# A change to a kernel

A Trainium2 kernel in raw Bass. Each change is traced through the code before it is run; then its result is given, and at the end why.

## The inputs

The reference program's inputs, by name, type and shape:

~~~text
L0_attn_a_x: float32 [2, 512, 256]
L0_attn_a_w_qkv: float32 [5120, 256]
L0_attn_a_w_o: float32 [256, 2048]
L0_attn_a_q_norm_w: float32 [128]
L0_attn_a_q_norm_b: float32 [128]
L0_attn_a_k_norm_w: float32 [128]
L0_attn_a_k_norm_b: float32 [128]
L0_attn_b_Wq: bfloat16 [256, 256]
L0_attn_b_bq: bfloat16 [256]
L0_attn_b_Wk: bfloat16 [256, 64]
L0_attn_b_bk: bfloat16 [64]
L0_attn_b_Wv: bfloat16 [256, 64]
L0_attn_b_bv: bfloat16 [64]
L0_attn_b_Wo: bfloat16 [256, 256]
L0_ffn_router_w: float32 [64, 256]
L0_ffn_router_bias: float32 [64]
L0_ffn_gate_w: float32 [64, 64, 256]
L0_ffn_up_w: float32 [64, 64, 256]
L0_ffn_down_w: float32 [64, 256, 64]
L0_ffn_sh_gate_w: float32 [2, 256, 256]
L0_ffn_sh_up_w: float32 [2, 256, 256]
L0_ffn_sh_down_w: float32 [2, 256, 256]
~~~

## The kernel

This version passes the check below. Parts that the changes do not touch are left out, as marked.

~~~python
from contextlib import ExitStack
import numpy as np
import concourse.bass as bass
from concourse import mybir
F32 = mybir.dt.float32
BF16 = mybir.dt.bfloat16
U32 = mybir.dt.uint32
ACT = mybir.ActivationFunctionType
ALU = mybir.AluOpType
AX = mybir.AxisListType.X
ds = bass.ds
P = 128
B, S, D = 2, 512, 256
N = B * S
NT = N // P
ST = S // P
KT = D // P
LN_EPS, HEAD_EPS = 1e-5, 1e-6
H, KV, HD = 16, 4, 128
REP = H // KV
QC, KC = REP * HD, HD
COLS = QC + 2 * KC
LAG = REP + 1
# ... lines 24 to 27 left out
BCOLS = QK + BKV * BD
SPLITS = 8
QUADS = B * BKV
# ... lines 31 to 39 left out
FT = SF // P
FAR = 4096.0
HUGE = 3e38
SCORE_AT = [2 * S - P, 2 * S, S, 0]
TURNED_AT = [0, S, 2 * S, 2 * S - P]
WIDE = 2 * S + 2 * P
IN_BANK = [[3], [2, 0], [1]]
NB = len(IN_BANK)
def program(nc, t, out):
    with ExitStack() as ctx:
        def sb(name, shape, dt=F32, stack=ctx):
            return stack.enter_context(nc.sbuf_tensor(name, shape, dt))
        def sem(name):
            return ctx.enter_context(nc.semaphore(name))
        ps = ctx.enter_context(nc.psum_tensor("ps", [P, 8, 512], F32))
        wide = ps[:, 4:7, :].rearrange("p a b -> p (a b)")
        x = sb("x_res", [P, NT, D])
        xn = sb("xn", [P, NT, D])
        xnT = sb("xnT", [P, KT, N])
        ident = sb("ident", [P, P])
        identb = sb("identb", [P, P], BF16)
        maskb = sb("maskb", [P, S], BF16)
        half = sb("half", [P, 8])
        ln_st = sb("ln_st", [P, NT, 6])
        ln_mv = sb("ln_mv", [P, NT, 2])
        ln_ve = sb("ln_ve", [P, NT])
        ln_rs = sb("ln_rs", [P, NT])
        in_a = ExitStack()
        sums = sb("sums", [P, 2, ST], F32, in_a)
        negmax = sb("negmax", [P, 2, ST], F32, in_a)
        rinv = sb("rinv", [P, ST], F32, in_a)
        wo = sb("w_o", [P, H, D], F32, in_a)
        oT = sb("oT", [P, H, B, S], F32, in_a)
        wq = sb("w_qkv_a", [P, 2, KT, COLS], F32, in_a)
        wg = sb("w_gate", [P, KT, QC], F32, in_a)
        cosf = sb("cosf", [P, ST, HD], F32, in_a)
        sinf = sb("sinf", [P, ST, HD], F32, in_a)
        nvec = sb("nvec", [P, 4, HD], F32, in_a)
        rotA = sb("rotA", [P, 2, ST, HD], F32, in_a)
        rotB = sb("rotB", [P, 2, ST, HD], F32, in_a)
        biasT = sb("biasT", [P, 2, S], F32, in_a)
        nq = sb("nq", [P, REP + 1, HD], F32, in_a)
        ma = sb("ma", [P, REP + 1, HD], F32, in_a)
        mb = sb("mb", [P, REP + 1, HD], F32, in_a)
        hst = sb("hst", [P, REP + 1, 6], F32, in_a)
        hmv = sb("hmv", [P, REP + 1, 2], F32, in_a)
        hve = sb("hve", [P, REP + 1], F32, in_a)
        hneg = sb("hneg", [P, REP + 1], F32, in_a)
        hgo = sb("hgo", [P, 1], F32, in_a)
        hrs = sb("hrs", [P, REP + 1], F32, in_a)
        hnm = sb("hnm", [P, REP + 1], F32, in_a)
# ... lines 91 to 97 stand in the diff
        low = ExitStack()
        lg = sb("lg", [P, NT, E], F32, low)
        lb = sb("lb", [P, NT, E], F32, low)
        ex = sb("ex", [P, NT, E], F32, low)
# ... lines 102 to 130 left out
        hup = xg[:].rearrange("p g d -> p (g d)").rearrange("p (c s) -> p c s", s=S)
        low.close()
        low = ExitStack()
        bqkv = sb("b_qkv_rows", [P, B, BKV * (BREP + 1), ST, BD], F32, low)
# ... lines 135 to 138 left out
        bqkT = sb("b_qkT", [P, 3, BREP + 1, S], BF16, low)
# ... lines 140 to 143 left out
        bo = sb("b_o", [P, 2, S], F32, low)
        low.close()
        boN = xnT[:].rearrange("p k n -> p (k n)").rearrange("p (b n c) -> p b n c", b=B, n=ST)
        boT = xn[:].rearrange("p n d -> p (n d)").rearrange("p (b k s) -> p b k s", b=B, k=KT)
# ... lines 148 to 151 left out
        bmxT = at_wd[:, RING * WIDE:RING * WIDE + S].bitcast(BF16).rearrange("p (a s) -> p a s", a=2)
# ... lines 153 to 172 left out
        y_dram = nc.dram_tensor("y_rows", [SLOTS, D], F32).ap()
        ld_x = [sem(f"ld_x{i}") for i in range(2)]
        ld_id = sem("ld_id")
        ld_mask = sem("ld_mask")
# ... lines 177 to 182 stand in the diff
        half_ready = sem("half_ready")
        ln_stats = sem("ln_stats")
        ln_aggr = sem("ln_aggr")
        ln_var = sem("ln_var")
        ln_rstd = sem("ln_rstd")
        xn_ready = sem("xn_ready")
        xn_turned = sem("xn_turned")
# ... lines 190 to 196 stand in the diff
        kv_mm = sem("kv_mm")
        gate_mm = sem("gate_mm")
        gate_done = sem("gate_done")
        v_done = sem("v_done")
# ... lines 201 to 208 left out
        qk_turned = sem("qk_turned")
        qkT_done = sem("qkT_done")
# ... lines 211 to 218 left out
        oT_done = sem("oT_done")
# ... lines 220 to 289 left out
        b_rinv = sem("b_rinv")
        b_bn = sem("b_bn")
        b_ot = sem("b_ot")
        b_oc = sem("b_oc")
# ... lines 294 to 299 stand in the diff
        SMALL_HEADS = QUADS * BREP
        OUT_STEPS = (29, 30, 31, 33)
        small = ps[:, 0:NB, :].rearrange("p a b -> p (a b)")
        heads20 = lambda v: v.rearrange("p (h d) -> p h d", d=BD)
        NQ = BREP * ST
        def parts_of(slot):
# ... lines 306 to 311 stand in the diff
        def first_bank(r):
            return 4 if r < LAG and r % 2 == 1 else 0
        def group_of(r, i):
            return r // 8 if i is None else i + r // 8
        def over_tiles(v, swapped=False):
            v = v.rearrange("p (a b) -> p a b", a=2)
# ... lines 318 to 324 stand in the diff
        def _(sp):
            sp.dma_start(x[:, 0:ST, :], t["x"][0].rearrange("(n p) d -> p n d", p=P)).then_inc(ld_x[0], 16)
            sp.dma_start(ident[:], t["ident"]).then_inc(ld_id, 16)
            sp.dma_start(wq[:, 0], t["w_qkv"][0]).then_inc(ld_wq[0], 16)
            sp.dma_start(nvec[:], t["nvec"]).then_inc(ld_const, 16)
            sp.dma_start(cosf[:], t["cosf"]).then_inc(ld_const, 16)
            sp.dma_start(sinf[:], t["sinf"]).then_inc(ld_const, 16)
            sp.dma_start(x[:, ST:NT, :], t["x"][1].rearrange("(n p) d -> p n d", p=P)).then_inc(ld_x[1], 16)
            sp.dma_start(identb[:], t["identb"]).then_inc(ld_mask, 16)
            sp.dma_start(maskb[:], t["maskb"]).then_inc(ld_mask, 16)
            for g in range(KV):
                if g >= 2:
# ... lines 337 to 350 stand in the diff
                sp.dma_start(tile[:], t[name]).then_inc(ld_sh, 16)
            sp.dma_start(wgu[:], t["w_gateup"]).then_inc(ld_gu, 16)
            sp.wait_ge(wo_mm, NT)
            sp.dma_start(wd[:], t["w_down"]).then_inc(ld_dn, 16)
            for tile, name in ((bb, "b_bias"), (bcos, "b_cos"), (bsin, "b_sin"), (pick, "b_pick")):
                sp.dma_start(tile[:], t[name]).then_inc(ld_b, 16)
            def experts(l):
                sp.wait_ge(xn_ready, (2 * l + 2) * NT)
                if l > 0:
                    for g in range(GROUPS):
                        sp.wait_ge(xg_in[g], l * 16)
                sp.dma_start(xn_dram.rearrange("(n p) d -> p n d", p=P), xn[:]).then_inc(xn_out, 16)
                for g in range(GROUPS):
                    sp.wait_ge(yg_done, l * GROUPS + g + 1)
                    sp.dma_start(y_dram[g * P:(g + 1) * P, :], yg[:, g % 2]).then_inc(y_out[g % 2], 16)
            experts(0)
            sp.wait_ge(b_pv, QUADS)
            sp.dma_start(wd[:], t["w_down"]).then_inc(ld_dn, 16)
            experts(1)
            for n in range(0, NT, 2):
                sp.wait_ge(x_added, 3 * NT + n + 2)
                sp.dma_start(out.rearrange("b (n p) d -> p (b n) d", p=P)[:, n:n + 2], x[:, n:n + 2]).then_inc(stored, 16)
            sp.wait_ge(stored, NT // 2 * 16)
        @block.gpsimd
        def _(pool):
            pool.memset(half[:], -0.5).then_inc(half_ready, 1)
            pool.wait_ge(half_ready, 1)
            def ln_power(r, b):
# ... lines 379 to 386 stand in the diff
                    if r >= 1:
                        pool.wait_ge(norm_done, s * (REP + 1))
# ... lines 389 to 400 stand in the diff
                pool.memset(bv[:, :, :, BD:BD + 1], 1.0).then_inc(bv_zero, 1)
                pool.memset(bv[:, :, :, BD + 1:], 0.0).then_inc(bv_zero, 1)
                pool.memset(bz[:], 0.0).then_inc(bv_zero, 1)
                def by_cos(Q):
# ... lines 405 to 409 left out
                    pool.tensor_tensor(bt1[:, Q % 2].rearrange("p (h c) -> p h c", h=BREP + 1), rows.rearrange("p h n d -> p h (n d)"),
                                       bcos[:].unsqueeze(1).broadcast_to([P, BREP + 1, ST * BD]), ALU.mult).then_inc(b_t1, 1)
                    return rows
                def by_sin(Q, rows):
                    turned = lambda v: v.rearrange("p h n (u d) -> p (h n) u d", u=2)
                    pool.tensor_tensor(bt2[:, Q % 2].rearrange("p (h u d) -> p h u d", u=2, d=BD // 2), turned(rows)[:, :, ::-1],
                                       turned(bsin[:]), ALU.mult).then_inc(b_t2, 1)
                def rotated(Q):
                    pool.wait_ge(b_t1, Q + 1)
                    pool.wait_ge(b_t2, Q)
                    pool.tensor_tensor(bt1[:, Q % 2], bt1[:, Q % 2], bt2[:, Q % 2], ALU.add).then_inc(b_rot, 1)
# ... lines 421 to 434 left out
                def masked(u):
                    for c, at in enumerate((0, TURNED_AT[3])):
                        pool.wait_ge(b_exp, NB * u + 2 + c)
                        v = bP[:, u % RING, at:at + 2 * S] if c == 0 else bP[:, u % RING, at:at + 2 * P]
# ... lines 439 to 458 left out
            def experts(l):
                def hidden(c):
                    pool.wait_ge(sh_act, l * 8 + c + 1)
                    pool.wait_ge(sh_up, l * EARLY + c + 1)
                    at = hsh[:, c % FT, (c // FT) * S:(c // FT + 1) * S]
                    pool.tensor_tensor(at, at, hup[:, c], ALU.mult).then_inc(sh_h, 1)
                for b in range(B):
                    ln_power(2 * l + 1, b)
# ... lines 467 to 483 left out
                for n in range(NT):
# ... lines 485 to 491 left out
                    if l == 0 and n >= NT - 2:
                        ln_power(2, n - (NT - 2))
# ... lines 494 to 496 left out
        @block.scalar
        def _(act):
            def xnT_copies(r, some=range(NT // 2)):
# ... lines 500 to 507 stand in the diff
                    if r >= 2:
                        act.wait_ge(rope_done, s - 1)
                    bank = first_bank(r - 1)
                    for h in range(REP + 1):
# ... lines 512 to 522 stand in the diff
                        act.wait_ge(p_turned, s - LAG)
                    for bank, tiles in enumerate(IN_BANK):
                        act.wait_ge(max_done, (s - LAG) * NB + bank + 1)
                        for i4 in tiles:
                            at = SCORE_AT[i4]
                            op = nc.scalar.activation(probs[:, at:at + (i4 + 1) * P], wide[:, at:at + (i4 + 1) * P],
                                                      ACT.Exp, bias=negmax[:, kp, i4:i4 + 1], scale=-1.0,
                                                      accum_out=sums[:, kp, i4:i4 + 1])
                        op.then_inc(exp_done, 1)
                if 1 <= r <= TILES:
                    act.wait_ge(kv_mm, s)
                    if r >= LAG + 1:
                        act.wait_ge(pv_mm, s - LAG)
                    nc.scalar.copy(vA[:, ((r - 1) // ST) % 2, (r - 1) % ST],
                                   ps[:, first_bank(r - 1) + 1, KC:2 * KC]).then_inc(v_done, 1)
                if r == 1:
# ... lines 539 to 544 stand in the diff
                        nc.scalar.copy(pT[:, a:b], wide[:, a:b]).then_inc(pT_done, 1)
            steps(act, step)
            def small_heads():
                def rows_out(c):
# ... lines 549 to 575 left out
                xnT_copies(2, (0, 1))
# ... lines 577 to 579 left out
                xnT_copies(2, (2, 3))
# ... lines 581 to 589 left out
                def exponentials(u):
                    if u >= RING:
                        act.wait_ge(b_pv, (u - RING) // BREP + 1)
                    for bank, (a, w) in enumerate(((0, S), (S, S), (2 * S, 2 * P))):
                        act.wait_ge(b_ks, NB * u + bank + 1)
                        nc.scalar.activation(bP[:, u % RING, a:a + w], wide[:, a:a + w], ACT.Exp, scale=SMALL_SCALE).then_inc(b_exp, 1)
# ... lines 596 to 603 left out
                for s in range(SMALL_HEADS + AGO):
# ... lines 605 to 607 left out
                    if h == 0 and Q >= 1 and Q <= QUADS:
# ... lines 609 to 611 left out
                        nc.scalar.copy(bmxT[:, (Q - 1) % 2], ps[:, 7, 0:S // 2].bitcast(BF16)).then_inc(b_mxT, 1)
# ... lines 613 to 621 left out
            def experts(l):
                xnT_copies(2 * l + 1)
                act.wait_ge(shifted, l + 1)
                nc.scalar.activation(ex[:], lg[:], ACT.Exp).then_inc(ex_done, 1)
                def hidden_act(c):
                    act.wait_ge(sh_mm, (l * 8 + c + 1) * 2 - 1)
                    nc.scalar.activation(hsh[:, c % FT, (c // FT) * S:(c // FT + 1) * S], ps[:, c % 2, :],
# ... lines 629 to 657 left out
        def _(dve):
            def masked_maximum(dst, scores, i4):
                return dve.tensor_tensor_reduce(out=scores, in0=scores, in1=maskb[:, S - (i4 + 1) * P:], scale=-1.0, scalar=HUGE,
                                                op0=ALU.add, op1=ALU.min, accum_out=dst)
            def ln_tile(r, n):
                if r > 0:
                    dve.wait_ge(x_added, (r - 1) * NT + n + 1)
                dve.bn_stats(ln_st[:, n], x[:, n]).then_inc(ln_stats, 1)
            def ln_moments(r, b):
                for n in range(b * ST, (b + 1) * ST):
                    dve.wait_ge(ln_stats, r * NT + n + 1)
                    dve.bn_aggr(ln_mv[:, n], ln_st[:, n]).then_inc(ln_aggr, 1)
                dve.wait_ge(ln_aggr, r * NT + (b + 1) * ST)
                at = slice(b * ST, (b + 1) * ST)
                dve.tensor_scalar(ln_ve[:, at], ln_mv[:, at, 1], LN_EPS, None, ALU.add).then_inc(ln_var, 1)
            def ln_apply(r, b):
                dve.wait_ge(ln_rstd, 2 * r + b + 1)
                for n in range(b * ST, (b + 1) * ST):
                    dve.tensor_scalar(xn[:, n], x[:, n], ln_mv[:, n, 0:1], ln_rs[:, n:n + 1], ALU.subtract,
                                      ALU.mult).then_inc(xn_ready, 1)
            def ln_behind(r, n):
                ln_tile(r, n)
                if n % ST == ST - 1:
# ... lines 681 to 705 stand in the diff
                dve.tensor_tensor(x[:, n], x[:, n], ps[:, OUT_BANK[n % len(OUT_BANK)], 0:D], ALU.add).then_inc(x_added, 1)
                ln_behind(1, n)
            def step(s, r, i=None):
                J = REP + 1
                def rotated():
# ... lines 711 to 716 left out
                    dve.tensor_tensor(plain(mb[:, 0:REP]), swapped(nq[:, 0:REP]),
                                      plain(rotB[:, 0, n:n + 1]).broadcast_to([P, REP, 2, HD // 2]), ALU.mult).then_inc(rotB_done, 1)
                    dve.tensor_tensor(plain(mb[:, REP:J]), swapped(nq[:, REP:J]), plain(rotB[:, 1, n:n + 1]),
                                      ALU.mult).then_inc(rotB_done, 1)
                    if r >= 2:
                        dve.wait_ge(rope_done, s - 1)
                    dve.tensor_tensor(ma[:, 0:REP], nq[:, 0:REP], rotA[:, 0, n:n + 1].broadcast_to([P, REP, HD]),
                                      ALU.mult).then_inc(rotA_done, 1)
                    dve.tensor_tensor(ma[:, REP], nq[:, REP], rotA[:, 1, n], ALU.mult).then_inc(rotA_done, 1)
                    dve.wait_ge(rotA_done, s * 2)
                    dve.wait_ge(rotB_done, s * 2)
                    dve.tensor_tensor(mb[:], ma[:], mb[:], ALU.add).then_inc(rope_done, 1)
                def query_moments():
# ... lines 730 to 732 left out
                    for h in range(REP):
                        dve.bn_stats(hst[:, h], ps[:, first_bank(r), h * HD:(h + 1) * HD]).then_inc(st_step, 1)
                def turned():
                    m = r - 1
                    st, n = (m // ST) % 2, m % ST
                    if r == 1:
                        dve.wait_ge(tab_ready, 2)
                    dve.wait_ge(qk_turned, s)
                    dve.tensor_tensor(kT[:, st, n * P:(n + 1) * P], ps[:, 2, 0:P], biasT[:, 1, n * P:(n + 1) * P],
                                      ALU.add).then_inc(qkT_done, 1)
                    dve.tensor_tensor(qT[:, st, :, n * P:(n + 1) * P], ps[:, 3, :].rearrange("p (h q) -> p h q", h=REP),
                                      biasT[:, 0:1, n * P:(n + 1) * P].broadcast_to([P, REP, P]), ALU.add).then_inc(qkT_done, 1)
                def key_moments():
                    dve.wait_ge(kv_mm, s + 1)
                    dve.bn_stats(hst[:, REP], ps[:, first_bank(r) + 1, 0:HD]).then_inc(st_step, 1)
# ... lines 748 to 752 left out
                    if 1 <= r < LAG:
                        dve.wait_ge(head_rs, s)
                    dve.tensor_scalar(hve[:], hmv[:, :, 1], HEAD_EPS, None, ALU.add).then_inc(st_done, 1)
                    dve.tensor_scalar(hneg[:], hmv[:, :, 0], -1.0, None, ALU.mult).then_inc(st_done, 1)
# ... lines 757 to 764 stand in the diff
                if LAG <= r < LAST - 1:
                    kp = (r - LAG) % 2
                    for bank, tiles in enumerate(IN_BANK):
                        dve.wait_ge(s_mm, (s - LAG) * NB + bank + 1)
                        for i4 in tiles:
                            at = SCORE_AT[i4]
                            op = masked_maximum(negmax[:, kp, i4:i4 + 1], wide[:, at:at + (i4 + 1) * P], i4)
                        op.then_inc(max_done, 1)
                if LAG <= r <= TILES:
                    rotated()
                if LAG <= r < LAST - 1:
# ... lines 776 to 780 left out
                    for i4 in range(ST):
                        at = SCORE_AT[i4]
                        dve.tensor_scalar(probs[:, at:at + (i4 + 1) * P], probs[:, at:at + (i4 + 1) * P],
                                          rinv[:, i4:i4 + 1], 0.5, ALU.mult, ALU.mult).then_inc(p_normed, 1)
                if r >= LAG + 1:
# ... lines 786 to 795 stand in the diff
                if LAG <= r <= TILES:
                    turned()
                if LAG <= r < TILES:
                    query_moments()
                if LAG <= r < TILES:
# ... lines 801 to 804 left out
            def small_heads():
# ... lines 806 to 808 left out
                dve.tensor_tensor(bt2[:, 0].rearrange("p (h u d) -> p h u d", u=2, d=BD // 2), turned(bqkv[:, 0, 0:BREP + 1])[:, :, ::-1],
                                  turned(bsin[:]), ALU.mult).then_inc(first_t2, 1)
                dve.wait_ge(b_t1, 1)
                dve.wait_ge(first_t2, 1)
                dve.tensor_tensor(bt1[:, 0], bt1[:, 0], bt2[:, 0], ALU.add).then_inc(first_rot, 1)
# ... lines 814 to 825 left out
                def maxima(s):
# ... lines 827 to 829 left out
                    for bank, tiles in enumerate(IN_BANK):
                        dve.wait_ge(b_s, NB * s + bank + 1)
                        for i4 in tiles:
                            at = SCORE_AT[i4]
                            op = masked_maximum(bneg[:, Q % 2, i4, h:h + 1], small[:, at:at + (i4 + 1) * P], i4)
# ... lines 835 to 851 left out
                def turned_out(Q, unit, bank):
# ... lines 853 to 856 left out
                    dve.tensor_copy(bqkT[:, Q % 3, a:b].rearrange("p h s -> p (h s)"),
                                    ps[:, bank, :].bitcast(BF16)[:, 0:(b - a) * S]).then_inc(b_qkT, 1)
                def normed(Q):
# ... lines 860 to 866 left out
                    dve.tensor_tensor(boN[:, b, :, g * BREP * BD:(g + 1) * BREP * BD].rearrange("p n (h d) -> p n h d", d=BD),
                                      rows[:, :, 0:BD].rearrange("p (n h) d -> p n h d", n=ST),
                                      brinv[:].rearrange("p (n h) -> p n h", n=ST).unsqueeze(3).broadcast_to([P, ST, BREP, BD]),
                                      ALU.mult).then_inc(b_bn, 1)
                def add_small(b, c, bank):
                    dve.wait_ge(b_wo, b * 2 + c + 1)
                    at = b * ST + 2 * c
                    dve.tensor_tensor(x[:, at:at + 2], x[:, at:at + 2], ps[:, bank, :].rearrange("p (n d) -> p n d", n=2),
                                      ALU.add).then_inc(x_added, 2)
                    for n in range(at, at + 2):
                        ln_tile(3, n)
# ... lines 878 to 891 left out
                ln_moments(3, 0)
# ... lines 893 to 895 left out
                ln_moments(3, 1)
                dve.wait_ge(b_wo, 2 * B)
                for b in range(B):
                    ln_apply(3, b)
            def experts(l):
# ... lines 901 to 913 left out
                link(dve.tensor_tensor(lb[:], bank, rbias[:].unsqueeze(1).broadcast_to([P, NT, E]), ALU.add))
# ... lines 915 to 927 left out
                link(dve.tensor_tensor(prod[:, 0:2], hot[:, 0:2], hot[:, 2:4], ALU.add))
                linked()
                dve.tensor_tensor(chosen[:], prod[:, 0], prod[:, 1], ALU.add).then_inc(chosen_done, 1)
                dve.wait_ge(ex_done, l + 1)
                link(dve.tensor_reduce(rz[:, 0], ex[:], AX, ALU.add))
# ... lines 933 to 935 left out
                link(dve.tensor_tensor(ex[:], ex[:], over_e(rz[:, 1]), ALU.mult))
# ... lines 937 to 939 left out
                dve.scalar_tensor_tensor(out=count[:], in0=chosen[:], scalar=-FAR, in1=ahead, op0=ALU.mult,
                                         op1=ALU.add).then_inc(counted, 1)
# ... lines 942 to 951 left out
                dve.scalar_tensor_tensor(out=token_of[:], in0=found[:, :, 0], scalar=float(P), in1=found_row[:],
                                         op0=ALU.mult, op1=ALU.add).then_inc(tokens_ready, 1)
                for it in range(1, GROUPS + 3):
                    if it <= GROUPS:
# ... lines 956 to 959 left out
                        for c in range(2):
                            dve.scalar_tensor_tensor(out=hg[:, g % 2, c], in0=gact[:, g % 2], scalar=parity[:, c:c + 1],
                                                     in1=ps[:, 2 + g % 2, F:2 * F], op0=ALU.mult, op1=ALU.mult).then_inc(hg_done, 1)
# ... lines 963 to 969 left out
                    if it <= 4 * TOPK:
                        linked()
                        if piece == 0:
                            link(dve.tensor_tensor(prod[:, j], hot[:, j], ex[:], ALU.mult))
                        elif piece == 1:
                            link(dve.tensor_reduce(score[:, j], prod[:, j], AX, ALU.add))
                        elif piece == 2:
                            link(dve.tensor_tensor(prod[:, j], hot[:, j], ahead, ALU.mult))
                        else:
                            link(dve.tensor_reduce(place[:, j], prod[:, j], AX, ALU.add))
                    elif it == 4 * TOPK + 1:
# ... lines 981 to 983 left out
                        link(dve.tensor_reduce(rz[:, 0], score[:].rearrange("p j n -> p n j"), AX, ALU.add))
                        linked()
                        dve.scalar_tensor_tensor(out=slot_of[:], in0=expert[:], scalar=float(CAP), in1=slot[:],
                                                 op0=ALU.mult, op1=ALU.add).then_inc(slots_ready, 1)
                        link(dve.reciprocal(rz[:, 1], rz[:, 0]))
                        link(dve.tensor_tensor(score[:], score[:], kept[:], ALU.mult))
                        linked()
                        link(dve.tensor_tensor(share[:], score[:], rz[:, 1].unsqueeze(1).broadcast_to([P, TOPK, NT]), ALU.mult))
                linked()
                assert done == (l + 1) * ROUTE, done
                for n in range(NT):
                    dve.wait_ge(sd_mm, l * NT + n + 1)
                    dve.tensor_tensor(x[:, n], x[:, n], ps[:, 4 + n % 4, 0:D], ALU.add).then_inc(sd_add, 1)
                    dve.wait_ge(rows_in[n % 2], (l * NT // 2 + n // 2 + 1) * TOPK * 16)
                    dve.wait_ge(sd_add, l * NT + n + 1)
                    for j in range(TOPK):
                        if j > 0:
                            dve.wait_ge(mixed, (l * NT + n) * (TOPK - 1) + j)
                        dve.scalar_tensor_tensor(out=x[:, n], in0=gath[:, n % 2, j], scalar=share[:, j, n:n + 1],
                                                 in1=x[:, n], op0=ALU.mult, op1=ALU.add) \
                            .then_inc(mixed if j < TOPK - 1 else x_added, 1)
                    if EARLY + n < 8:
# ... lines 1006 to 1008 left out
                        at = hsh[:, c % FT, (c // FT) * S:(c // FT + 1) * S]
                        dve.tensor_tensor(at, at, ps[:, 2 + c % 2, :], ALU.mult).then_inc(sh_late, 1)
# ... lines 1011 to 1015 left out
        @block.tensor
        def _(pe):
            def turn_xn(r, b):
                for n in range(b * ST, (b + 1) * ST):
# ... lines 1020 to 1026 stand in the diff
            pe.wait_ge(xnT_ready, ST // 2)
            def turn_tables():
                pe.wait_ge(tab_step, 2)
                for c in range(2):
                    for n in range(ST):
                        mm = pe.transpose(ps[:, 6 + c, n * P:(n + 1) * P], bias_part[c][0][:, n], ident[:])
                    mm.then_inc(tab_turned, 1)
            def project(dst, s, r, i, a, b):
                st, n = (r // ST) % 2, r % ST
                col = st * S + n * P
                for k in range(KT):
                    if i is None:
                        w = wq[:, (r // 8) % 2, k, a:b]
                    else:
                        w = wq[:, ds((i + r // 8) % 2, 1), k, a:b].rearrange("p a b -> p (a b)")
                    mm = pe.matmul(dst, xnT[:, k, col:col + P], w, start=(k == 0), stop=(k == KT - 1))
                return mm
            def project_out(n):
                if n == 0:
                    pe.wait_ge(ld_wo, 16)
                    pe.wait_ge(oT_done, HEADS - REP)
                if n == ST:
                    pe.wait_ge(oT_done, HEADS)
                if n >= len(OUT_BANK):
                    pe.wait_ge(x_added, n - len(OUT_BANK) + 1)
                for h in range(H):
# ... lines 1053 to 1058 stand in the diff
                    project_out(ST - 1)
                if LAG <= r < LAST - 1:
                    k = r - LAG
                    st, h = (k // REP) % 2, k % REP
                    if h == 0:
# ... lines 1064 to 1069 stand in the diff
                        for i4 in tiles:
                            at = SCORE_AT[i4]
                            mm = pe.matmul(wide[:, at:at + (i4 + 1) * P], qT[:, st, h, i4 * P:(i4 + 1) * P],
                                           kT[:, st, 0:(i4 + 1) * P], start=True, stop=True)
                        mm.then_inc(s_mm, 1)
                if r >= LAG + 1:
                    st = ((r - LAG - 1) // REP) % 2
                    pe.wait_ge(pT_done, (s - LAG) * 3)
                    if r > TILES:
                        pe.wait_ge(v_done, TILES)
                    if r >= LAG + 2:
                        pe.wait_ge(oT_done, s - LAG - 1)
                    for j in range(ST):
                        mm = pe.matmul(ps[:, 7, j * P:S], vA[:, st, j], pT[:, TURNED_AT[j]:TURNED_AT[j] + S - j * P],
                                       start=(j == 0), stop=(j == ST - 1))
                    mm.then_inc(pv_mm, 1)
                if LAST - ST <= r < LAST - 1:
                    project_out(r - (LAST - ST))
                def turn_last():
# ... lines 1089 to 1096 stand in the diff
                def project_queries(s, r):
                    if r % 8 == 0:
                        g = group_of(r, i)
                        if i is None:
# ... lines 1101 to 1109 left out
                def project_keys(s, r):
                    if r >= LAG:
                        pe.wait_ge(v_done, s)
                    elif r >= 2:
# ... lines 1114 to 1128 stand in the diff
                    if r < TILES:
                        project_queries(s, r)
                    if r <= TILES:
                        turn_last()
                    if r < TILES:
                        project_keys(s, r)
                if LAG <= r < LAST - 1:
                    pe.wait_ge(p_normed, (s - LAG + 1) * ST)
                    for i4 in range(ST):
                        for j in range(i4 + 1):
                            src = SCORE_AT[i4] + j * P
# ... lines 1140 to 1158 stand in the diff
            for b in range(B):
                turn_xn(1, b)
            def small_heads():
                def project_small(b):
                    for n in range(b * ST, (b + 1) * ST):
                        pe.matmul(ps[:, n, 0:BCOLS], ones[:], bb[:], start=True, stop=False)
                        for k in range(KT):
                            mm = pe.matmul(ps[:, n, 0:BCOLS], xnT[:, k, n * P:(n + 1) * P], wb[:, k],
                                           start=False, stop=(k == KT - 1))
                        mm.then_inc(b_mm, 1)
                def turn_unit(Q, unit, bank):
# ... lines 1170 to 1174 left out
                    for c, h in enumerate(((BREP,), (0, 1), (2, 3))[unit]):
# ... lines 1176 to 1179 left out
                turn_xn(2, 0)
                pe.wait_ge(xnT_ready, 2 * NT // 2 + ST // 2)
# ... lines 1182 to 1184 left out
                turn_xn(2, 1)
                pe.wait_ge(xnT_ready, 3 * NT // 2)
# ... lines 1187 to 1191 left out
                def query_scores(s, bank):
# ... lines 1193 to 1199 left out
                    for i4 in IN_BANK[bank]:
                        at = SCORE_AT[i4]
                        mm = pe.matmul(small[:, at:at + (i4 + 1) * P], bqkT[:, Q % 3, h, i4 * P:(i4 + 1) * P],
                                       bqkT[:, Q % 3, BREP, 0:(i4 + 1) * P], start=True, stop=True)
                    mm.then_inc(b_s, 1)
                def key_scores(u, bank):
# ... lines 1206 to 1213 left out
                    for j in ((0,), (1, 3), (2,))[bank]:
                        to = wide[:, TURNED_AT[j]:TURNED_AT[j] + S - j * P]
                        pe.matmul(to, bqkT[:, U % 3, BREP, j * P:(j + 1) * P], bqkT[:, U % 3, h, j * P:S], start=True, stop=False)
                        mm = pe.matmul(to, pick[:, h], bmxT[:, U % 2, j * P:S], start=False, stop=True)
# ... lines 1218 to 1228 left out
                def values(Q):
# ... lines 1230 to 1233 left out
                    for j in range(ST):
                        for h in range(BREP):
                            mm = pe.matmul(ps[h * 32:(h + 1) * 32, 3, j * P:S], bv[:, b * ST + j, g],
                                           bP[:, (Q * BREP + h) % RING, TURNED_AT[j]:TURNED_AT[j] + S - j * P],
                                           start=(j == 0), stop=(j == ST - 1))
                    mm.then_inc(b_pv, 1)
                def heads_turned(Q):
                    pe.wait_ge(b_ov, Q + 1)
                    for n in range(ST):
                        mm = pe.transpose(ps[:, 3, n * P:(n + 1) * P], bo[:, Q % 2, n * P:(n + 1) * P], ident[:])
                    mm.then_inc(b_nt, 1)
                def result_turned(b, k, bank):
                    pe.wait_ge(b_bn, BKV * (b + 1))
                    for n in range(ST):
                        mm = pe.transpose(ps[:, bank, n * P:(n + 1) * P], boN[:, b, n, k * P:(k + 1) * P], ident[:])
# ... lines 1249 to 1297 left out
            def experts(l):
                if l > 0:
                    for b in range(B):
                        turn_xn(3, b)
                pe.wait_ge(xnT_ready, (2 * l + 2) * NT // 2)
                if l == 0:
                    pe.wait_ge(ld_sh, 12 * 16)
                for n in range(NT):
                    for k in range(KT):
                        mm = pe.matmul(ps[:, 4, n * E:(n + 1) * E], xnT[:, k, n * P:(n + 1) * P], wr[:, k],
                                       start=(k == 0), stop=(k == KT - 1))
                mm.then_inc(r_mm, 1)
                def hidden_mm(c):
                    for bank, w in ((c % 2, wsg), (2 + c % 2, wsu)):
                        for k in range(KT):
                            mm = pe.matmul(ps[:, bank, :], w[:, k, (c % FT) * P:(c % FT + 1) * P],
                                           xnT[:, k, (c // FT) * S:(c // FT + 1) * S], start=(k == 0), stop=(k == KT - 1))
# ... lines 1315 to 1341 left out
                for it in range(GROUPS + 3):
# ... lines 1343 to 1358 left out
                    if 2 <= it <= GROUPS + 1:
# ... lines 1360 to 1363 left out
                        pe.transpose(ps[:, 4, 0:P], hg[:, g % 2].rearrange("p c f -> p (c f)"), ident[:]).then_inc(hg_turned, 1)
# ... lines 1365 to 1418 left out
        "cosf": by_tile(np.concatenate([c, c], 1)),
        "sinf": by_tile(np.concatenate([-s, s], 1)),
    }
def laid_out(i):
# ... lines 1423 to 1425 left out
    gate = w[H * HD:2 * H * HD].reshape(KV, QC, D)
# ... lines 1427 to 1436 left out
    bias = np.zeros((P, BCOLS), bw[3].dtype)
    bias[0] = np.concatenate([grouped(bw[3], bw[4]), bw[5]])
# ... lines 1439 to 1465 left out
~~~

## The check

Each version is built for the chip and then run in the instruction-level simulator with its race detector on. The run must end, and the outputs must be finite and agree with the reference within bounds. A version can fail by a data race, a semaphore race, a deadlock, NaN or inf, wrong values, a read of memory that it has not written, or a refusal by the build. The simulator fills memory that was never written with NaN and refuses most reads of bytes that still belong to an earlier tile.

## Change 1, to the kernel above

~~~diff
--- before.py
+++ after.py
@@ -91,7 +91,8 @@
         qT = sb("qT", [P, 2, REP, S], F32, in_a)
         kT = sb("kT", [P, 2, S], F32, in_a)
         vA = sb("vA", [P, 2, ST, HD], F32, in_a)
-        gate = sb("gate", [P, 2, S], F32, in_a)
+        qbias = sb("qbias", [P, 2, S], F32, in_a)
+        lnm = sb("lnm", [P, 2, ST], F32, in_a)
         pT = sb("pT", [P, WIDE], F32, in_a)
         probs = sb("probs", [P, WIDE], F32, in_a)
         in_a.close()
@@ -177,6 +178,8 @@
         ld_const = sem("ld_const")
         scaled = sem("scaled")
         bias_step = sem("bias_step")
+        ln_negated = sem("ln_negated")
+        ln_shift = sem("ln_shift")
         ld_wq = [sem(f"ld_wq{i}") for i in range(2)]
         ld_wg = sem("ld_wg")
         ld_wo = sem("ld_wo")
@@ -190,7 +193,6 @@
         xnT_ready = sem("xnT_ready")
         tab_step = sem("tab_step")
         tab_made = sem("tab_made")
-        key_step = sem("key_step")
         tab_turned = sem("tab_turned")
         tab_ready = sem("tab_ready")
         q_mm = sem("q_mm")
@@ -294,6 +296,14 @@
         b_wo = sem("b_wo")
         TILES, HEADS = 2 * KV * ST, 2 * KV * REP
         LAST = HEADS + LAG + 1
+        AHEAD = 2 * REP
+        GATES_AT = ((0, 1), (), (), (2, 3), (4, 5, 6, 7))
+        def gate_bank(k):
+            if k >= AHEAD:
+                return 2
+            return 2 + k if k < 2 else 6 + k % 2
+        def gated(k):
+            return oT[:, (k // (2 * REP)) * REP + k % REP, (k // REP) % 2]
         def steps(eng, body):
             for s in range(LAST):
                 body(s, s)
@@ -306,6 +316,8 @@
             v = stack[:, slot].rearrange("p h n c d -> p (h n) c d")
             return v[:, 0:NQ], v[:, NQ:]
         TURN_AT = (0, 4, 4, 4)
+        def turn_bank(r, c):
+            return TURN_AT[r] + c + (4 if r == 0 and c >= 2 else 0)
         EARLY = 6
         MARKED_BY = (0, 0, 0, 1, 3, NT)
         OUT_BANK = (0, 1, 3)
@@ -318,7 +330,7 @@
             v = v[:, ::-1, :] if swapped else v
             return v.unsqueeze(1).broadcast_to([P, ST, 2, HD // 2])
         halves = lambda a: a.rearrange("p n (a b) -> p n a b", a=2)
-        bias_part = [[v.rearrange("p (n d) -> p n d", d=HD) for v in (gate[:, 0], gate[:, 1])],
+        bias_part = [[v.rearrange("p (n d) -> p n d", d=HD) for v in (qbias[:, 0], qbias[:, 1])],
                      [v.rearrange("p (n d) -> p n d", d=HD) for v in (probs[:, 0:S], pT[:, 0:S])]]
         block = ctx.enter_context(nc.Block())
         @block.sync
@@ -337,14 +349,11 @@
                     sp.wait_ge(kv_mm, 8 * (g - 1))
                 if g > 0:
                     sp.dma_start(wq[:, g % 2], t["w_qkv"][g]).then_inc(ld_wq[g % 2], 16)
-                if g >= 2:
-                    sp.wait_ge(gate_mm, 8 * (g - 1))
-                if g != 1:
-                    sp.dma_start(wg[:], t["w_gate"][max(g - 1, 0)]).then_inc(ld_wg, 16)
+                if g >= 1:
+                    sp.wait_ge(gate_mm, AHEAD * g)
+                sp.dma_start(wg[:], t["w_gate"][g]).then_inc(ld_wg, 16)
                 if g == 1:
                     sp.dma_start(wo[:], t["w_o"]).then_inc(ld_wo, 16)
-            sp.wait_ge(gate_mm, 8 * (KV - 1))
-            sp.dma_start(wg[:], t["w_gate"][KV - 1]).then_inc(ld_wg, 16)
             sp.wait_ge(oT_done, HEADS)
             for tile, name in ((wsg, "w_sgate"), (wsu, "w_sup"), (wsd, "w_sdown"), (wr, "w_router"),
                                (rbias, "rbias"), (iota, "iota"), (near, "near"), (number, "number"), (nought, "nought"), (parity, "parity"), (tri, "tri"), (ones, "ones")):
@@ -379,8 +388,12 @@
                 pool.wait_ge(ln_var, 2 * r + b + 1)
                 at = slice(b * ST, (b + 1) * ST)
                 pool.tensor_tensor(ln_rs[:, at], ln_ve[:, at], half[:, at], ALU.pow).then_inc(ln_rstd, 1)
-            for b in range(B):
-                ln_power(0, b)
+            def bias_table(c):
+                for i, half_table in enumerate((cosf, sinf)):
+                    pool.tensor_tensor(halves(bias_part[c][i]), halves(half_table[:]), over_tiles(nvec[:, 2 * c + 1], i == 1), ALU.mult).then_inc(bias_step, 1)
+                pool.wait_ge(bias_step, 2 * c + 2)
+                pool.tensor_tensor(bias_part[c][0], bias_part[c][0], bias_part[c][1], ALU.add).then_inc(tab_step, 1)
+            ln_power(0, 0)
             def step(s, r, i=None):
                 if r < TILES:
                     pool.wait_ge(st_done, 2 * (s + 1))
@@ -389,12 +402,14 @@
                     pool.tensor_tensor(hrs[:], hve[:], half[:, 0:REP + 1], ALU.pow).then_inc(head_pow, 1)
                     pool.wait_ge(head_pow, s + 1)
                     pool.tensor_tensor(hnm[:], hneg[:], hrs[:], ALU.mult).then_inc(head_rs, 1)
+                if r == 0:
+                    ln_power(0, 1)
+                    pool.wait_ge(ln_rstd, 2)
+                    pool.wait_ge(ln_negated, 1)
+                    pool.tensor_tensor(lnm[:, 1], lnm[:, 0], ln_rs[:, ST:], ALU.mult).then_inc(ln_shift, 1)
+                    bias_table(1)
             pool.wait_ge(scaled, 1)
-            for c, (half_table, v) in enumerate(((cosf, nvec[:, 1]), (sinf, nvec[:, 1]))):
-                pool.tensor_tensor(halves(bias_part[0][c]), halves(half_table[:]), over_tiles(v, c == 1), ALU.mult).then_inc(bias_step, 1)
-            pool.wait_ge(bias_step, 2)
-            pool.tensor_tensor(bias_part[0][0], bias_part[0][0], bias_part[0][1], ALU.add).then_inc(tab_step, 1)
-            pool.wait_ge(tab_made, 4)
+            bias_table(0)
             steps(pool, step)
             def small_heads():
                 pool.wait_ge(x_added, 2 * NT)
@@ -500,8 +515,11 @@
                 for c in some:
                     act.wait_ge(xn_turned, r * NT + 2 * c + 2)
                     nc.scalar.copy(xnT[:, :, c * 2 * P:(c + 1) * 2 * P].rearrange("p k (n q) -> p n k q", n=2),
-                                   ps[:, TURN_AT[r] + c, :].rearrange("p (n k q) -> p n k q", n=2, k=KT)).then_inc(xnT_ready, 1)
-            xnT_copies(0)
+                                   ps[:, turn_bank(r, c), :].rearrange("p (n k q) -> p n k q", n=2, k=KT)).then_inc(xnT_ready, 1)
+            xnT_copies(0, (0, 1))
+            def gate_out(k):
+                act.wait_ge(gate_mm, k + 1)
+                nc.scalar.activation(gated(k), ps[:, gate_bank(k), :], ACT.Tanh, scale=0.5).then_inc(gate_done, 1)
             def step(s, r, i=None):
                 if 1 <= r <= TILES:
                     act.wait_ge(head_rs, s)
@@ -512,11 +530,11 @@
                         src = ps[:, bank, h * HD:(h + 1) * HD] if h < REP else ps[:, bank + 1, 0:HD]
                         nc.scalar.activation(nq[:, h], src, ACT.Identity, bias=hnm[:, h:h + 1],
                                              scale=hrs[:, h:h + 1]).then_inc(norm_done, 1)
-                if r >= LAG + 1:
-                    act.wait_ge(gate_mm, s - LAG)
-                    if r >= LAG + 3:
-                        act.wait_ge(oT_done, s - LAG - 2)
-                    nc.scalar.activation(gate[:, (r - LAG - 1) % 2], ps[:, 2, :], ACT.Tanh, scale=0.5).then_inc(gate_done, 1)
+                if r >= LAG + 1 and r - LAG - 1 + AHEAD < HEADS:
+                    gate_out(r - LAG - 1 + AHEAD)
+                if r == 1:
+                    for k in GATES_AT[0]:
+                        gate_out(k)
                 if LAG <= r < LAST - 1:
                     kp = (r - LAG) % 2
                     if r >= LAG + 1:
@@ -539,6 +557,15 @@
                     for c in range(2):
                         act.wait_ge(tab_turned, c + 1)
                         nc.scalar.copy(biasT[:, c], ps[:, 6 + c, :]).then_inc(tab_ready, 1)
+                    act.wait_ge(ln_shift, 1)
+                    for n in range(ST, NT):
+                        nc.scalar.activation(xn[:, n], x[:, n], ACT.Identity, bias=lnm[:, 1, n - ST:n - ST + 1],
+                                             scale=ln_rs[:, n:n + 1]).then_inc(xn_ready, 1)
+                if r == 2:
+                    xnT_copies(0, (2, 3))
+                if 1 < r < LAG:
+                    for k in GATES_AT[r]:
+                        gate_out(k)
                 if LAG <= r < LAST - 1:
                     act.wait_ge(p_turned, s - LAG + 1)
                     for a, b in ((0, S), (S, 2 * S), (2 * S, WIDE)):
@@ -681,25 +708,23 @@
                     ln_moments(r, n // ST)
                 if n == NT - 2 or n == NT - 1:
                     ln_apply(r, n - (NT - 2))
-            for b in range(B):
-                dve.wait_ge(ld_x[b], 16)
-                for n in range(b * ST, (b + 1) * ST):
-                    ln_tile(0, n)
-                ln_moments(0, b)
-                if b == 0:
-                    ln_apply(0, 0)
-                    dve.wait_ge(ld_const, 3 * 16)
-                    dve.tensor_scalar(nvec[:, 0:2], nvec[:, 0:2], HD ** -0.5, None, ALU.mult).then_inc(scaled, 1)
-            ln_apply(0, 1)
+            dve.wait_ge(ld_x[0], 16)
+            for n in range(ST):
+                ln_tile(0, n)
+            ln_moments(0, 0)
+            ln_apply(0, 0)
+            dve.wait_ge(ld_const, 3 * 16)
+            dve.tensor_scalar(nvec[:, 0:2], nvec[:, 0:2], HD ** -0.5, None, ALU.mult).then_inc(scaled, 1)
             dve.wait_ge(scaled, 1)
             for c in range(2):
                 dve.tensor_tensor(halves(rotA[:, c]), halves(cosf[:]), over_tiles(nvec[:, 2 * c]), ALU.mult).then_inc(tab_made, 1)
                 dve.tensor_tensor(halves(rotB[:, c]), halves(sinf[:]), over_tiles(nvec[:, 2 * c], True), ALU.mult).then_inc(tab_made, 1)
-            def key_bias():
-                for c, table in enumerate((cosf, sinf)):
-                    dve.tensor_tensor(halves(bias_part[1][c]), halves(table[:]), over_tiles(nvec[:, 3], c == 1), ALU.mult).then_inc(key_step, 1)
-                dve.wait_ge(key_step, 2)
-                dve.tensor_tensor(bias_part[1][0], bias_part[1][0], bias_part[1][1], ALU.add).then_inc(tab_step, 1)
+            def second_half():
+                dve.wait_ge(ld_x[1], 16)
+                for n in range(ST, NT):
+                    ln_tile(0, n)
+                ln_moments(0, 1)
+                dve.tensor_scalar(lnm[:, 0], ln_mv[:, ST:, 0], -1.0, None, ALU.mult).then_inc(ln_negated, 1)
                 dve.wait_ge(tab_made, 4)
             def add_output(n):
                 dve.wait_ge(wo_mm, n + 1)
@@ -757,8 +782,8 @@
                 if r < LAG:
                     query_moments()
                     key_moments()
-                    if r == 1:
-                        key_bias()
+                    if r == 0:
+                        second_half()
                     if r >= 1:
                         rotated()
                         turned()
@@ -786,10 +811,7 @@
                     k = r - LAG - 1
                     dve.wait_ge(pv_mm, s - LAG)
                     dve.wait_ge(gate_done, s - LAG)
-                    g, h = group_of(k, i), k % REP
-                    dst = oT[:, g * REP + h, (k // REP) % 2] if i is None else \
-                        oT[:, ds(g * REP + h, 1), (k // REP) % 2].rearrange("p a b -> p (a b)")
-                    dve.scalar_tensor_tensor(out=dst, in0=gate[:, k % 2], scalar=1.0, in1=ps[:, 7, :], op0=ALU.add,
+                    dve.scalar_tensor_tensor(out=gated(k), in0=gated(k), scalar=1.0, in1=ps[:, 7, :], op0=ALU.add,
                                              op1=ALU.mult).then_inc(oT_done, 1)
                 if r >= LAST - ST + 1:
                     add_output(r - (LAST - ST + 1))
@@ -1020,7 +1042,7 @@
                     pe.wait_ge(xn_ready, r * NT + n + 1)
                     for k in range(KT):
                         at = (n % 2 * KT + k) * P
-                        mm = pe.transpose(ps[:, TURN_AT[r] + n // 2, at:at + P], xn[:, n, k * P:(k + 1) * P], ident[:])
+                        mm = pe.transpose(ps[:, turn_bank(r, n // 2), at:at + P], xn[:, n, k * P:(k + 1) * P], ident[:])
                     mm.then_inc(xn_turned, 1)
             pe.wait_ge(ld_id, 16)
             turn_xn(0, 0)
@@ -1053,6 +1075,14 @@
                     mm = pe.matmul(ps[:, OUT_BANK[n % len(OUT_BANK)], 0:D], oT[:, h, n // ST, (n % ST) * P:(n % ST + 1) * P],
                                    wo[:, h], start=(h == 0), stop=(h == H - 1))
                 mm.then_inc(wo_mm, 1)
+            def project_gate(k):
+                if k % AHEAD == 0:
+                    pe.wait_ge(ld_wg, 16 * (k // AHEAD + 1))
+                st, h = (k // REP) % 2, k % REP
+                for c in range(KT):
+                    mm = pe.matmul(ps[:, gate_bank(k), :], wg[:, c, h * HD:(h + 1) * HD], xnT[:, c, st * S:(st + 1) * S],
+                                   start=(c == 0), stop=(c == KT - 1))
+                mm.then_inc(gate_mm, 1)
             def step(s, r, i=None):
                 J = REP + 1
                 if r == LAST - 1:
@@ -1064,6 +1094,7 @@
                         pe.wait_ge(qkT_done, 2 * (s - 1))
                     if r == LAG:
                         pe.wait_ge(v_done, s - 1)
+                        pe.wait_ge(gate_done, AHEAD)
                     for bank, tiles in enumerate(IN_BANK):
                         if r >= LAG + 1:
                             pe.wait_ge(pT_done, (s - LAG - 1) * 3 + bank + 1)
@@ -1089,8 +1120,10 @@
                     pe.wait_ge(rope_done, s)
                     if r >= 2:
                         pe.wait_ge(qkT_done, 2 * s - 2)
+                    if r == 1:
+                        pe.wait_ge(gate_done, len(GATES_AT[0]))
                     if r >= LAG + 1:
-                        pe.wait_ge(gate_done, s - LAG)
+                        pe.wait_ge(gate_done, min(s - LAG + AHEAD, HEADS))
                     for h in range(REP):
                         pe.transpose(ps[:, 3, h * P:(h + 1) * P], mb[:, h], ident[:])
                     pe.transpose(ps[:, 2, 0:P], mb[:, REP], ident[:]).then_inc(qk_turned, 1)
@@ -1114,15 +1147,21 @@
                         pe.wait_ge(v_done, s - 1)
                     project(ps[:, first_bank(r) + 1, 0:2 * KC], s, r, i, QC, QC + 2 * KC).then_inc(kv_mm, 1)
                 if r < LAG:
+                    if r == 3:
+                        pe.wait_ge(xnT_ready, NT // 2)
                     for tile in (0, 1) if r == 0 else (r + 1,) if r + 1 < LAG else ():
                         project_queries(tile, tile)
                         project_keys(tile, tile)
-                    if r == 0:
-                        turn_xn(0, 1)
                     if r == 1:
                         turn_tables()
+                    if r == 2:
                         pe.wait_ge(ld_mask, 2 * 16)
-                        pe.wait_ge(xnT_ready, NT // 2)
+                        pe.wait_ge(tab_ready, 2)
+                        turn_xn(0, 1)
+                    for k in GATES_AT[r]:
+                        if k >= 4:
+                            pe.wait_ge(gate_done, k - 1)
+                        project_gate(k)
                     if r >= 1:
                         turn_last()
                 else:
@@ -1140,19 +1179,13 @@
                             at = TURNED_AT[j] + (i4 - j) * P
                             mm = pe.transpose(wide[:, at:at + P], probs[:, src:src + P], ident[:])
                     mm.then_inc(p_turned, 1)
-                    k = r - LAG
-                    st, h = (k // REP) % 2, k % REP
-                    if k % 8 == 0:
-                        g = group_of(k, i)
-                        pe.wait_ge(ld_wg, 16 * (g + 1))
-                    if r <= TILES:
-                        pe.wait_ge(qkT_done, 2 * s - 1)
-                    if r >= LAG + 1:
-                        pe.wait_ge(gate_done, s - LAG)
-                    for c in range(KT):
-                        mm = pe.matmul(ps[:, 2, :], wg[:, c, h * HD:(h + 1) * HD], xnT[:, c, st * S:(st + 1) * S],
-                                       start=(c == 0), stop=(c == KT - 1))
-                    mm.then_inc(gate_mm, 1)
+                    k = r - LAG + AHEAD
+                    if k < HEADS:
+                        if r <= TILES:
+                            pe.wait_ge(qkT_done, 2 * s - 1)
+                        if r >= LAG + 1:
+                            pe.wait_ge(gate_done, k)
+                        project_gate(k)
             steps(pe, step)
             for n in range(ST, NT):
                 project_out(n)
~~~

### Trace

1. The diff, in order.
   - SBUF: `gate` becomes `qbias` (same shape), and `lnm` [P,2,4] is added (32 bytes).
   - Semaphores: `ln_negated` and `ln_shift` are added, `key_step` is removed.
   - Helpers: `AHEAD`=8, `GATES_AT`, `gate_bank`, `gated` (slices of `oT`) and `turn_bank`.
   - `bias_part[0]` moves to `qbias`.
   - SP: `w_gate[g]` loads after `gate_mm` 8g.
   - Pool: `bias_table`; the second-half power, `lnm[:,1]` and the key table go in step 0; its `tab_made` wait is removed.
   - ACT: gates at new steps, second-half `xn` at r=1, copies of banks 6 and 7 at r=2.
   - DVE: `second_half` at r=0; the output is made in place in `oT`.
   - PE: `project_gate`, with moved waits and turns.

2. Constants: TILES=HEADS=32, LAG=5, LAST=38. `gate_bank` gives k=0..7 → 2,3,6,7,6,7,6,7, then 2. `gated(k)` is `oT[:, (k//8)*4+k%4, (k//4)%2]`. The old `dst` with `group_of(k, None)=k//8` is the same slice. The printed `steps` calls `body(s, s)`, so i is None and every index is a Python number. `[P,512]` matches `ps[:, bank, :]`.

3. Space. Growth is 32 bytes. The shared tensors total 26,720 bytes and the `in_a` stack about 163,700, together about 190,400 of roughly 212,992. It fits. `wo` and `oT` lie below the changed tensors and keep their addresses. `pT` and `probs` move by 32 bytes, and are finished once `oT_done` reaches 32.

4. Start. PE turns n=0..3 into banks 0,1 (`turn_bank(0,0..1)`), ACT copies, and PE waits `xnT_ready` 2. Step 0 projects tile 0 into banks 0,1 and tile 1 into 4,5, then gates 0,1 into banks 2,3. They read only `xnT` columns 0..511 (st=0) and wait `ld_wg` 16. Nobody used banks 2,3 before. ACT reads them at r=1. Does PE's `turn_last` at r=1 overwrite them too soon? `if r == 1: pe.wait_ge(gate_done, len(GATES_AT[0]))` waits for 2, both gates.

5. Second-half normalisation. DVE: `ld_x[1]`, stats, moments (ends on a `ln_aggr` wait before reading `ln_mv`), `ln_var`, then `lnm[:,0]` = -mean with `ln_negated`. Pool step 0: `ln_power(0, 1)` waits `ln_var` 2, then `ln_rstd` 2 and `ln_negated` 1, then writes `lnm[:,1]` = -mean·rs with `ln_shift`. ACT waits `ln_shift` 1 and forms x·rs + lnm[:,1], equal to (x-mean)·rs. Its `x`, `ln_rs` and `lnm` reads all follow through that chain. Scale and bias are [P,1] operands, legal for ACTIVATE by the Trainium skill's ScalarE page.

6. `xn_ready` now has two incrementers. Could an ACT increment meet PE's waits for 1..4? ACT reaches its first increment only after `xnT_copies(0, (0, 1))`, which waits `xn_turned` 4, itself past PE's wait for 4. Waits 5..8 can be met by ACT alone, since DVE's next `ln_apply` is round 1, behind `x_added`. Ordered.

7. Tables. `bias_table(0)` runs after `scaled`, with `bias_step` 2 and `tab_step` 1. `bias_table(1)` uses `nvec[:, 3]`, the same sources as the removed `key_bias`, and waits `bias_step` 4. Both `tab_step` increments are Pool's. It writes `probs` and `pT`; PE reads `probs` after `tab_step` 2, and ACT refills both at r=5 behind `tab_turned`. The `tab_made` wait removed from Pool guarded DVE's `rotA`/`rotB`; the printed Pool head-step code never reads them. DVE reads them in `rotated` at r=1, after `second_half`'s own `dve.wait_ge(tab_made, 4)`.

8. Could step 0 or 1 deadlock? DVE's `st_done` increments stand in the block after `key_moments`' stats, before the r==0 call in `if r < LAG`. Pool passes `st_done` 2, makes `head_rs` 1, then waits for DVE's second half, which needs only `ld_x[1]` and its own results. ACT step 1 runs norms, gates 0,1, v copy, then the `tab_turned` wait. PE step 1 projects tile 2 (`v_done` 1, earlier in ACT's step), then turns the tables. No cycle.

9. Banks 6,7 after the tables. PE r=2: `tab_ready` 2, then `turn_xn(0, 1)` into `turn_bank(0,2..3)`=6,7. ACT r=2 copies after its norms and v copy, and PE's tile 3 needs only those earlier ACT parts. Tile 4, the first with st=1, is projected at r=3 after `xnT_ready` 4. That wait also frees banks 6,7 for gates 2,3. At r=4, gates 4..7 wait `gate_done` 3,4,5,6: gate 4 needs gate 2 out of bank 6, gate 5 gate 3 out of 7, gate 6 gate 4, gate 7 gate 5. ACT drains 2,3 at r=3 and 4..7 at r=4, without needing PE's later `turn_last`. Closed.

10. Entering r=5: scores write banks 4..6. `pe.wait_ge(gate_done, AHEAD)` requires gate 7 copied, so 6 and 7 are free, bank 7 for the first pv at r=6. The `ld_mask` wait at r=2 precedes the first `s_mm`, hence DVE's `maskb` reads.

11. Bank 2 in the steady part. r=5: `turn_last` writes the key there; gate k=8 waits `qkT_done` 9, and DVE's first increment of the pair is the key read. r=6: `turn_last` waits `gate_done` min(9,32)=9, gate 8 copied. ACT copies gate 8 at r=6, before its exponentials. r=16: PE waits 19, projects gate 19. r=28: waits 31, projects gate 31. ACT's condition `r - LAG - 1 + AHEAD < HEADS` ends at r=29 with gate 31; PE at r=29 waits 32. Counts meet; no 33rd gate exists.

12. Weights. SP g=1: `wq` load, then `gate_mm` 8 (end of r=4), load 2; gate 8 waits `ld_wg` 32. g=2: `kv_mm` 8, `gate_mm` 16 (r=12), needed at k=16 (r=13). g=3: `gate_mm` 24 (r=20), needed at r=21. `wq[3]` is issued after r=15 and needed at tile 24. No load overwrites unread weights and no circular wait appears.

13. The in-place output. At r=6 DVE waits `pv_mm` 1 and `gate_done` 1, reads and writes `gated(0)`. Later gates go to other slices, so the removed `oT_done` wait in ACT has nothing left to guard. Last head: `gate_done` 32. `project_out(0)` waits `oT_done` 28, covering batch-0 heads up to k=27. One PSUM input and one SBUF input is legal.

14. Left-out lines could still name `gate` or `key_step`; none printed does. The riskiest new access is gates 4 and 6 and the first scores sharing bank 6, closed by `pe.wait_ge(gate_done, k - 1)` and `pe.wait_ge(gate_done, AHEAD)`. The two-engine `xn_ready` is next, closed by `xn_turned` 4. No fault was found; the forecast is a pass.

Verdict before the run: it passes the check (chance of passing: 90 in 100).

### Result

The version passed the check. It also gave the right result on a Trainium2 chip.

## Why change 1 passed

A near version failed with a data race:

~~~text
PsumBankConflict: PSUM bank conflict (core 0): PE WRITE(ps) and the earlier Activation READ(ps) both use PSUM bank 2, partitions 0-31, and nothing orders them: the earlier instruction is Activation instruction #17 and engine PE is only synchronized with Activation instructions through #16.
Prior Instruction I-999 : ACT TensorCopy wait:S[xn_turned]>=6 out=[dt.float32@xnT_set+512:[[2048, 128], [128, 2], [1024, 2], [1, 128]]] in=[dt.float32@ps_set+1024:[[4096, 128], [1, 512]]]  update:S[xnT_ready]++1
[cut]
~~~

From that version to this one (the hunks that bear on the fault; 2 others are left out):

~~~diff
--- before.py
+++ after.py
@@ -317,4 +317,6 @@
             return v[:, 0:NQ], v[:, NQ:]
         TURN_AT = (0, 4, 4, 4)
+        def turn_bank(r, c):
+            return TURN_AT[r] + c + (4 if r == 0 and c >= 2 else 0)
         EARLY = 6
         MARKED_BY = (0, 0, 0, 1, 3, NT)
@@ -514,5 +516,5 @@
                     act.wait_ge(xn_turned, r * NT + 2 * c + 2)
                     nc.scalar.copy(xnT[:, :, c * 2 * P:(c + 1) * 2 * P].rearrange("p k (n q) -> p n k q", n=2),
-                                   ps[:, TURN_AT[r] + c, :].rearrange("p (n k q) -> p n k q", n=2, k=KT)).then_inc(xnT_ready, 1)
+                                   ps[:, turn_bank(r, c), :].rearrange("p (n k q) -> p n k q", n=2, k=KT)).then_inc(xnT_ready, 1)
             xnT_copies(0, (0, 1))
             def gate_out(k):
@@ -560,4 +562,5 @@
                         nc.scalar.activation(xn[:, n], x[:, n], ACT.Identity, bias=lnm[:, 1, n - ST:n - ST + 1],
                                              scale=ln_rs[:, n:n + 1]).then_inc(xn_ready, 1)
+                if r == 2:
                     xnT_copies(0, (2, 3))
                 if 1 < r < LAG:
@@ -1040,5 +1043,5 @@
                     for k in range(KT):
                         at = (n % 2 * KT + k) * P
-                        mm = pe.transpose(ps[:, TURN_AT[r] + n // 2, at:at + P], xn[:, n, k * P:(k + 1) * P], ident[:])
+                        mm = pe.transpose(ps[:, turn_bank(r, n // 2), at:at + P], xn[:, n, k * P:(k + 1) * P], ident[:])
                     mm.then_inc(xn_turned, 1)
             pe.wait_ge(ld_id, 16)
@@ -1147,4 +1148,6 @@
                     project(ps[:, first_bank(r) + 1, 0:2 * KC], s, r, i, QC, QC + 2 * KC).then_inc(kv_mm, 1)
                 if r < LAG:
+                    if r == 3:
+                        pe.wait_ge(xnT_ready, NT // 2)
                     for tile in (0, 1) if r == 0 else (r + 1,) if r + 1 < LAG else ():
                         project_queries(tile, tile)
@@ -1152,9 +1155,9 @@
                     if r == 1:
                         turn_tables()
+                    if r == 2:
+                        pe.wait_ge(ld_mask, 2 * 16)
+                        pe.wait_ge(tab_ready, 2)
                         turn_xn(0, 1)
-                        pe.wait_ge(ld_mask, 2 * 16)
                     for k in GATES_AT[r]:
-                        if r == 2:
-                            pe.wait_ge(tab_ready, 2)
                         if k >= 4:
                             pe.wait_ge(gate_done, k - 1)
~~~

The change could most easily break where the second half's transposes share PSUM banks with other work.

In the near version, `TURN_AT[r] + n // 2` put tiles 4 to 7 in banks 2 and 3 during step 1. ACT's copy of bank 2, the one with `wait:S[xn_turned]>=6`, is its 17th instruction: 2 first copies, 5 norms, 2 gates, 1 value copy, 2 table copies and 4 `xn` tiles come before it. PE's `xn_ready` waits covered only those 16. `turn_last` then wrote `ps[:, 2, 0:P]` after waiting for `rope_done` and the first gates, neither of which follows that copy. The message does not name the PE instruction; this transpose is the likely one.

Now `turn_bank` gives banks 6 and 7, and the transposes run at r=2 behind `pe.wait_ge(tab_ready, 2)`, when ACT has copied the tables out. `turn_last` keeps banks 2 and 3. At the start of PE's step r=3, `pe.wait_ge(xnT_ready, NT // 2)` waits for all four copies, so gates 2 and 3 may reuse banks 6 and 7, and tile 4 may read its columns.

The deciding rule, from the message and the Trainium skill's PSUM page: accesses by two engines to one bank and quadrant need an order.

The trace in hindsight. The forecast was right. Step 9 decided it: it followed banks 6 and 7 from the tables through `turn_xn(0, 1)` to gates 2 to 7, with `xnT_ready` 4 between. Step 4 closed the gates' own use of banks 2 and 3 before the first `turn_last`. Neither says outright that moving the second-half copies off bank 2 is what keeps `turn_last` safe, which is the near version's fault.

The counts in steps 3, 11 and 12 recount correctly. Step 8 leans partly on left-out lines around the `st_done` increments. The pass settles, for the simulator, step 14's doubt about leftover uses of `gate` or `key_step`; the right result on a chip was reported separately.

To carry over. When transposes are moved later into a software pipeline, list every PE write to their PSUM banks up to the next reuse, and check that each is ordered after the ACT copy; a wait met by ACT's earlier instructions does not cover that copy.
